# A change to a kernel

A Trainium2 kernel in Tile for eight cores. Each change is traced through the code before it is run; then its result is given, and at the end why.

## The inputs

From the reference program:

~~~python
kernel_name = 'mk_adaln_d1_jaxref_r8_27b5dc'
~~~

The reference program's inputs, by name, type and shape, before any split over the cores:

~~~text
L0_attn_x: bfloat16 [2, 2048, 256]
L0_attn_Wq: bfloat16 [256, 256]
L0_attn_bq: bfloat16 [256]
L0_attn_Wk: bfloat16 [256, 256]
L0_attn_bk: bfloat16 [256]
L0_attn_Wv: bfloat16 [256, 256]
L0_attn_bv: bfloat16 [256]
L0_attn_Wg: bfloat16 [256, 256]
L0_attn_bg: bfloat16 [256]
L0_attn_Wo: bfloat16 [256, 256]
L0_attn_bo: bfloat16 [256]
L0_ffn_W_up: bfloat16 [1024, 256]
L0_ffn_W_gate: bfloat16 [1024, 256]
L0_ffn_W_down: bfloat16 [256, 1024]
L0_c: bfloat16 [2, 256]
L0_wmod: bfloat16 [256, 1536]
~~~

## The kernel

This version passes the check below.

~~~python
import numpy as np
import ml_dtypes
from concourse import mybir, bass
from concourse.libnrt import PhysicalAddress, get_dma_mask_from_physical, logical_to_physical_core_id
A = mybir.AluOpType
F = mybir.ActivationFunctionType
AX = mybir.AxisListType
BF = mybir.dt.bfloat16
F32 = mybir.dt.float32
NT = 4
D = 256
DE = 1024
def input_shard_spec():
    eight = ("core_a", "core_b", "hbm")
    return {
        "L0_attn_x": ("core_a", ("core_b", "hbm"), None),
        "L0_ffn_W_up": (eight, None),
        "L0_ffn_W_gate": (eight, None),
        "L0_ffn_W_down": (None, eight),
        "L0_c": ("core_a", None),
    }
def _static_table():
    p = np.arange(128)
    eye = np.eye(128, dtype=np.float32)
    blk = (p[:, None] // 16 == p[None, :] // 16).astype(np.float32)
    hsel = (p[:, None] // 16 == np.arange(8)[None, :]).astype(np.float32)
    m136 = np.concatenate([blk, hsel], axis=1)
    return np.concatenate([eye, m136, m136], axis=1).astype(ml_dtypes.bfloat16)
def _core_table():
    inv_freq = 1.0 / 10000.0 ** (np.arange(0, 16, 2, dtype=np.float32) / 16)
    tabs = []
    for r in range(8):
        t = (r % 4) * 512 + np.arange(4)[None, :] * 128 + np.arange(128)[:, None]
        ang = t[:, :, None].astype(np.float32) * inv_freq[None, None, :].astype(np.float32)
        cos, sin = np.cos(ang), np.sin(ang)
        cosr = np.repeat(cos, 2, axis=2)
        sinr = np.stack([sin, -sin], axis=-1).reshape(128, 4, 16)
        mask = np.array([1.0 if (q // 4 == r // 4 and q < r) else 0.0 for q in range(8)], np.float32)
        tabs.append(
            np.concatenate(
                [cosr.reshape(128, 64), sinr.reshape(128, 64), np.broadcast_to(mask, (128, 8))], axis=1
            )
        )
    return np.stack(tabs).astype(ml_dtypes.bfloat16)
def kernel(tc, ins, outs):
    nc = tc.nc
    V, S, G, T = nc.vector, nc.scalar, nc.gpsimd, nc.tensor
    out = outs[0]
    x = ins["L0_attn_x"]
    stat_d = nc.inline_tensor(_static_table(), name="stat_tab")
    core_d = nc.inline_tensor(_core_table(), name="core_tab")
    groups = [list(range(8))]
    with (
        tc.sbuf_pool(name="sb", bufs=1) as sb,
        tc.sbuf_pool(name="wk", bufs=2) as wk,
        tc.psum_pool(name="pt", bufs=2) as pt,
        tc.psum_pool(name="pm", bufs=4) as pm,
        tc.psum_pool(name="pa", bufs=2) as pa,
        tc.manual_schedule(),
    ):
        X = [sb.tile([128, 2, D], BF, name=f"X{pr}") for pr in range(2)]
        xt = lambda j: X[j // 2][:, j % 2, :]
        stat = sb.tile([128, 400], BF, name="stat")
        core = sb.tile([128, 136], BF, name="core")
        wraw = {n: sb.tile([128, 2, D], BF, name=f"raw{n}") for n in "kvgqo"}
        wT = {n: sb.tile([128, 2, D], BF, name=f"wT{n}") for n in "kvgqo"}
        wsh = [sb.tile([128, D], BF, name=f"wsh{i}") for i in range(3)]
        wmodA = sb.tile([128, 2, 512], BF, name="wmodA")
        wmodB = sb.tile([128, 2, 1024], BF, name="wmodB")
        brow = [sb.tile([128, D], BF, name=f"brow{i}") for i in range(4)]
        bocol = sb.tile([128, 2], BF, name="bocol")
        crow = sb.tile([1, D], BF, name="crow")
        part_all = sb.tile([128, 8, 4], F32, name="part_all")
        wall = sb.tile([128, 8, 2 * D], BF, name="wall")
        wdall = sb.tile([128, 8, D], BF, name="wdall")
        s_all = sb.tile([128, 8, 48], F32, name="s_all")
        every = [sb.tile([128, 8, D], BF, name=f"every{j}") for j in range(NT)]
        ident = stat[:, 0:128]
        mask = stat[:, 128:400].rearrange("p (h e) -> p h e", h=2)
        cosT = core[:, 0:64].rearrange("p (t e) -> p t e", t=NT)
        sinT = core[:, 64:128].rearrange("p (t e) -> p t e", t=NT)
        rmask = core[:, 128:136]
        xr = x[:, :, :].rearrange("o (t p) d -> p (o t) d", p=128)
        wm = ins["L0_wmod"][:, :].rearrange("(b p) n -> p b n", p=128)
        def load_w(n, key):
            nc.sync.dma_start(out=wraw[n][:], in_=ins[key][:, :].rearrange("(b p) d -> p b d", p=128))
        def load_b(i, key):
            nc.sync.dma_start(out=brow[i][0:1, :], in_=ins[key][:].rearrange("(o d) -> o d", o=1))
        def clear(j):
            G.memset(every[j][:].bitcast(F32), 0.0)
        ones = sb.tile([128, 128], BF, name="ones")
        V.memset(ones[:], 1.0)
        zt = sb.tile([128, 512], BF, name="zt")
        V.memset(zt[:], 0.0)
        dum = sb.tile([128, 8], F32, name="dum")
        V.memset(dum[:], 0.0)
        for i in range(4):
            V.memset(brow[i][:], 0.0)
        pid = nc.scalar.partition_id()
        nc.sync.dma_start(out=X[0][:], in_=xr[:, 0:2, :])
        nc.sync.dma_start(out=crow[:], in_=ins["L0_c"][:, :])
        nc.sync.dma_start(out=X[1][:], in_=xr[:, 2:4, :])
        nc.gpsimd.dma_start(out=stat[:], in_=stat_d[:, :])
        nc.gpsimd.dma_start(out=wsh[0][:], in_=ins["L0_ffn_W_up"][:, :])
        nc.gpsimd.dma_start(out=wsh[1][:], in_=ins["L0_ffn_W_gate"][:, :])
        nc.gpsimd.dma_start(
            out=wsh[2][:].rearrange("p (b e) -> p b e", b=2),
            in_=ins["L0_ffn_W_down"][:, :].rearrange("(b p) e -> p b e", p=128),
        )
        load_w("k", "L0_attn_Wk")
        nc.sync.dma_start(out=wmodA[:], in_=wm[:, :, 0:512])
        load_b(0, "L0_attn_bk")
        load_w("v", "L0_attn_Wv")
        load_b(1, "L0_attn_bv")
        load_w("q", "L0_attn_Wq")
        nc.sync.dma_start(out=wmodB[:], in_=wm[:, :, 512:1536])
        load_b(3, "L0_attn_bq")
        load_w("g", "L0_attn_Wg")
        load_b(2, "L0_attn_bg")
        load_w("o", "L0_attn_Wo")
        S.activation(dum[:, 4:5], dum[:, 0:1], F.Exp)
        onesf = sb.tile([128, 128], F32, name="onesf")
        V.memset(onesf[:], 1.0)
        twos = sb.tile([128, 128], BF, name="twos")
        V.memset(twos[:], 2.0)
        nhalf = sb.tile([128, 2], F32, name="nhalf")
        V.memset(nhalf[:], -0.5)
        vaug = [sb.tile([128, 2, 2, 136], BF, name=f"vaug{pr}") for pr in range(2)]
        for pr in range(2):
            V.memset(vaug[pr][:, :, :, 128:136], 1.0)
        s_loc = sb.tile([128, 48], F32, name="s_loc")
        V.memset(s_loc[:, 34:48], 0.0)
        part = sb.tile([128, 4], F32, name="part")
        V.memset(part[:, 3:4], 0.0)
        def warm(n):
            ps = pm.tile([128, 512], F32, name="mm")
            for _ in range(n):
                T.matmul(ps[:], zt[:, 0:128], zt[:], start=True, stop=True)
        warm(4)
        first = tc.collective(replica_groups=groups, shared_outs=[part_all[:], wall[:], wdall[:], s_all[:]], sems=4)
        cc = first.__enter__()
        sems = cc.sems
        def bcast(i, dst, src):
            inc = cc.remote_dma_broadcast_einops(dst, src, remote_sem=sems[i], repeat="R p f -> S p R f")
            cc.wait_inc(sems[i], inc, acquire=[dst])
        def stats(k, js):
            sts = []
            mv = wk.tile([128, 2, 2], F32, name=f"mv{k}")
            for i, src in enumerate(js):
                st = wk.tile([128, 6], F32, name=f"bnst{i}")
                V.bn_stats(st[:], src)
                sts.append(st)
            for i, st in enumerate(sts):
                V.bn_aggr(mv[:, i, :], st[:])
            ve = wk.tile([128, 2], F32, name="ve")
            V.tensor_scalar(ve[:], mv[:, :, 1], 1e-5, None, A.add)
            rs = wk.tile([128, 2], F32, name=f"rs{k}")
            if k == 0:
                G.tensor_tensor(rs[:], ve[:], nhalf[:], A.pow)
                return mv, rs
            nm = wk.tile([128, 2], F32, name="nm")
            V.tensor_scalar(nm[:], mv[:, :, 0], -1.0, None, A.mult)
            G.tensor_tensor(rs[:], ve[:], nhalf[:], A.pow)
            nmr = wk.tile([128, 2], F32, name="nmr")
            G.tensor_tensor(nmr[:], nm[:], rs[:], A.mult)
            return mv, rs, nmr
        csp = pt.tile([128, 2], F32, name="tp")
        for b in range(2):
            T.matmul(csp[:, b : b + 1], crow[0:1, b * 128 : (b + 1) * 128], ones[0:1, 0:1], start=True, stop=True)
        cth = wk.tile([128, 2], F32, name="cth")
        S.activation(cth[:], csp[:], F.Tanh, scale=0.5)
        nc.scalar.dma_start(out=core[:], in_=core_d[bass.ds(pid, 1), :, :].rearrange("o p f -> p (o f)"))
        warm(3)
        st0 = stats(0, [xt(0), xt(1)])
        chalf = wk.tile([128, 2], F32, name="chalf")
        V.tensor_scalar(chalf[:], csp[:], 0.5, None, A.mult)
        csil = sb.tile([128, 2], BF, name="csil")
        V.scalar_tensor_tensor(csil[:], cth[:], 1.0, chalf[:], A.add, A.mult)
        def part_abs(i):
            junk = wk.tile([128, D], BF, name="junk")
            S.activation(junk[:], wsh[i][:], F.Abs, accum_out=part[:, i : i + 1])
        part_abs(0)
        part_abs(1)
        st1 = stats(0, [xt(2), xt(3)])
        def mod_cols(w, offs):
            ps = pt.tile([128, len(offs)], F32, name="tp")
            for i, off in enumerate(offs):
                for b in range(2):
                    T.matmul(ps[:, i : i + 1], w[:, b, off : off + 128], csil[:, b : b + 1], start=(b == 0), stop=(b == 1))
            return ps
        def transpose_w(src, dst, eng):
            ps = pm.tile([128, 2, D], BF, name="mm")
            for eb in range(2):
                for db in range(2):
                    T.transpose(ps[:, db, eb * 128 : (eb + 1) * 128], src[:, eb, db * 128 : (db + 1) * 128], ident)
            if eng is S:
                S.activation(dst[:], ps[:], F.Copy)
            else:
                V.tensor_copy(dst[:], ps[:])
        def xnorm(st, i, src):
            mv, rs = st[0], st[1]
            xn = wk.tile([128, D], BF, name=f"xn{i}")
            V.tensor_scalar(xn[:], src, mv[:, i, 0:1], rs[:, i : i + 1], A.subtract, A.mult)
            return xn
        def xnorm_act(st, i, src):
            xn = wk.tile([128, D], BF, name=f"xn{i}")
            S.activation(xn[:], src, F.Identity, scale=st[1][:, i : i + 1], bias=st[2][:, i : i + 1])
            return xn
        def norm_mod(xns, modc, dst, eng=S):
            ps = []
            for db in range(2):
                p = pt.tile([128, 256], BF, name="tp")
                for i in range(2):
                    T.transpose(p[:, i * 128 : (i + 1) * 128], xns[i][:, db * 128 : (db + 1) * 128], ident)
                ps.append(p)
            V.tensor_scalar(dst[0][:], ps[0][:], modc[:, 2:3], modc[:, 0:1], A.mult, A.add)
            if eng is S:
                S.activation(dst[1][:], ps[1][:], F.Identity, scale=modc[:, 3:4], bias=modc[:, 1:2])
            else:
                V.tensor_scalar(dst[1][:], ps[1][:], modc[:, 3:4], modc[:, 1:2], A.mult, A.add)
        def bias_mm(i):
            ps = pm.tile([128, 2, D], F32, name="mm")
            T.matmul(ps[:], ones[:], brow[i][:].unsqueeze(1).to_broadcast([128, 2, D]), start=True, stop=False)
            return ps
        hT = [[sb.tile([128, 256], BF, name=f"hT{pr}{db}") for db in range(2)] for pr in range(2)]
        def project(ps, n, pr):
            for db in range(2):
                for jj in range(2):
                    T.matmul(
                        ps[:, jj, :], hT[pr][db][:, jj * 128 : (jj + 1) * 128], wT[n][:, db, :],
                        start=False, stop=(db == 1 and jj == 1),
                    )
        v4 = lambda t: t[:].rearrange("p t (h e) -> p t h e", h=16)
        r2 = lambda t: t[:].rearrange("p t (f e) -> p (t f) e", e=2)
        def tab(t, pr):
            return t[:, 2 * pr : 2 * pr + 2, :].unsqueeze(2).to_broadcast([128, 2, 16, 16])
        def feat_tile(nm):
            return wk.tile([128, 2, D], BF, name=nm)
        def evac(ps):
            kb = feat_tile("kb")
            S.activation(kb[:], ps[:], F.Copy)
            return kb
        def rope_c(kb, pr):
            kc = feat_tile("kc")
            V.tensor_tensor(v4(kc), v4(kb), tab(cosT, pr), A.mult)
            return kc
        def rope_s(kb, pr):
            ks = feat_tile("ks")
            V.tensor_tensor(v4(ks), v4(kb), tab(sinT, pr), A.mult)
            return ks
        def rope_r(kc, ks):
            kr = feat_tile("kr")
            V.tensor_tensor(r2(kr), r2(kc), r2(ks)[:, :, ::-1], A.add)
            return kr
        def neg_part(kr):
            mn = feat_tile("mn")
            V.tensor_scalar(mn[:], kr[:], 0.0, None, A.min)
            return mn
        def exp_part(mn):
            ex = feat_tile("ex")
            S.activation(ex[:], mn[:], F.Exp)
            return ex
        def elu_stt(kr, ex, dst):
            V.scalar_tensor_tensor(dst[:], kr[:], 0.0, ex[:], A.max, A.add)
        kf = [sb.tile([128, 2, D], BF, name=f"kf{pr}") for pr in range(2)]
        qf = [sb.tile([128, 2, D], BF, name=f"qf{pr}") for pr in range(2)]
        th = [sb.tile([128, 2, D], BF, name=f"th{pr}") for pr in range(2)]
        xa = [xnorm(st0, i, xt(i)) for i in range(2)]
        transpose_w(wraw["k"], wT["k"], S)
        mps = mod_cols(wmodA, (0, 128, 256, 384))
        modc = sb.tile([128, 4], F32, name="modc")
        V.tensor_copy(modc[:, 0:2], mps[:, 0:2])
        V.tensor_scalar(modc[:, 2:4], mps[:, 2:4], 1.0, None, A.add)
        norm_mod(xa, modc, hT[0])
        xb = [xnorm(st1, i, xt(2 + i)) for i in range(2)]
        part_abs(2)
        bcast(1, part_all[:], part[:])
        nc.gpsimd.dma_start(out=bocol[:], in_=ins["L0_attn_bo"][:].rearrange("(b p) -> p b", p=128))
        for j in range(NT):
            clear(j)
        kp0 = bias_mm(0)
        project(kp0, "k", 0)
        kb0 = evac(kp0)
        norm_mod(xb, modc, hT[1], V)
        transpose_w(wraw["v"], wT["v"], S)
        kp1 = bias_mm(0)
        project(kp1, "k", 1)
        kb1 = evac(kp1)
        kc0 = rope_c(kb0, 0)
        ks0 = rope_s(kb0, 0)
        kr0 = rope_r(kc0, ks0)
        kc1 = rope_c(kb1, 1)
        mn0 = neg_part(kr0)
        ks1 = rope_s(kb1, 1)
        kr1 = rope_r(kc1, ks1)
        mn1 = neg_part(kr1)
        vp = [bias_mm(1), bias_mm(1)]
        for pr in range(2):
            project(vp[pr], "v", pr)
        S.activation(vaug[0][:, :, :, 0:128], vp[0][:].rearrange("p t (h e) -> p t h e", h=2), F.Copy)
        ex0 = exp_part(mn0)
        S.activation(vaug[1][:, :, :, 0:128], vp[1][:].rearrange("p t (h e) -> p t h e", h=2), F.Copy)
        ex1 = exp_part(mn1)
        elu_stt(kr0, ex0, kf[0])
        tps = pt.tile([128, 32], F32, name="tp")
        T.matmul(tps[:], onesf[:], part_all[:].rearrange("p r f -> p (r f)"), start=True, stop=True)
        mps2 = mod_cols(wmodB, (256, 384, 512, 640, 0, 128, 768, 896))
        transpose_w(wraw["q"], wT["q"], S)
        transpose_w(wraw["g"], wT["g"], S)
        elu_stt(kr1, ex1, kf[1])
        warm(4)
        ssb = [sb.tile([128, 2, 136], BF, name=f"ssb{c}") for c in range(8)]
        def chunk_mm(c):
            ps = pm.tile([128, 2, 136], F32, name="mm")
            full, half = (c + 1) // 2, (c + 1) % 2
            for j in range(full):
                for hg in range(2):
                    T.matmul(
                        ps[:, hg, :], kf[j // 2][:, j % 2, hg * 128 : (hg + 1) * 128], vaug[j // 2][:, j % 2, hg, :],
                        start=(j == 0 and hg == 0), stop=(j == full - 1 and hg == 1 and not half),
                    )
            if half:
                for hg in range(2):
                    T.matmul(
                        ps[:, hg, :], kf[full // 2][0:64, full % 2, hg * 128 : (hg + 1) * 128],
                        vaug[full // 2][0:64, full % 2, hg, :], start=(full == 0 and hg == 0), stop=(hg == 1),
                    )
            return ps
        def chunk_direct(c):
            ps = chunk_mm(c)
            V.tensor_tensor(ssb[c][:], ps[:], mask, A.mult)
        raw = {}
        def chunk_evac(c):
            S.activation(raw[c][0][:], raw[c][1][:], F.Copy)
        def chunk_mask(c):
            G.tensor_tensor(ssb[c][:], raw[c][0][:], mask, A.mult)
        def chunk_pool(c, now=True):
            raw[c] = (sb.tile([128, 2, 136], BF, name=f"sraw{c}"), chunk_mm(c))
            if now:
                chunk_evac(c)
                chunk_mask(c)
        tot = wk.tile([128, 4], F32, name="tot")
        V.tensor_reduce(tot[:], tps[:].rearrange("p (r f) -> p f r", f=4), AX.X, A.add)
        modc2 = sb.tile([128, 8], F32, name="modc2")
        V.tensor_copy(modc2[:], mps2[:])
        scl = sb.tile([128, 4], F32, name="scl")
        V.tensor_scalar(scl[:], tot[:], 1.0 / (DE * D), 1e-8, A.mult, A.add)
        gcol = modc2[:, 4:8]
        gabs = wk.tile([128, 4], F32, name="gabs")
        V.scalar_tensor_tensor(gabs[:], gcol, -1.0, gcol, A.mult, A.max)
        gsg = wk.tile([128, 4], F32, name="gsg")
        V.tensor_scalar(gsg[:], gcol, 0.0, -0.5, A.is_ge, A.add)
        thr = sb.tile([128, 8], F32, name="thr")
        V.tensor_scalar(thr[:, 0:4], scl[:], 0.5, None, A.mult)
        V.tensor_scalar(thr[:, 4:8], scl[:], -0.5, None, A.mult)
        hg = wk.tile([128, 4], F32, name="hg")
        V.scalar_tensor_tensor(hg[:], gabs[:], 0.25, gsg[:], A.max, A.mult)
        V.tensor_scalar(modc2[:, 2:4], modc2[:, 2:4], 1.0, None, A.add)
        chunk_direct(7)
        V.tensor_reduce(
            s_loc[:, 0:32].rearrange("p (h e) -> p h e", h=2),
            ssb[7][:, :, 0:128].rearrange("p h (n e) -> p h e n", e=16),
            AX.X, A.add,
        )
        V.tensor_reduce(s_loc[:, 32:34], ssb[7][:, :, 128:136], AX.X, A.add)
        bcast(0, s_all[:], s_loc[:])
        wpn = [[sb.tile([128, D], BF, name=f"wpn{i}{sg}") for sg in "pn"] for i in range(3)]
        def tern(i):
            V.tensor_scalar(wpn[i][0][:], wsh[i][:], thr[:, i : i + 1], None, A.is_gt)
            V.tensor_scalar(wpn[i][1][:], wsh[i][:], thr[:, 4 + i : 5 + i], -1.0, A.is_lt, A.mult)
        def tern_transpose(iis, pay, dst, sem):
            ps = pm.tile([128, len(iis), 2, 128], F32, name="mm")
            last = (iis[-1], 1, 1)
            for k, i in enumerate(iis):
                for b in range(2):
                    for sg in range(2):
                        T.matmul(
                            ps[:, k, b, :], wpn[i][sg][:, b * 128 : (b + 1) * 128], ident,
                            start=(k == 0 and b == 0 and sg == 0), stop=((i, b, sg) == last),
                        )
            return lambda: (
                S.activation(pay[:], ps[:].rearrange("p i b e -> p (i b e)"), F.Copy),
                bcast(sem, dst[:], pay[:]),
            )
        tern(0)
        sgd = wk.tile([128, 1], F32, name="sgd")
        G.tensor_tensor(sgd[:], scl[:, 1:2], scl[:, 2:3], A.mult)
        hgs = wk.tile([128, 6], F32, name="hgs")
        G.tensor_tensor(hgs[:, 4:6], hg[:, 2:4], sgd[:].to_broadcast([128, 2]), A.mult)
        G.tensor_tensor(hgs[:, 0:2], hg[:, 0:2], bocol[:], A.mult)
        G.tensor_tensor(hgs[:, 2:4], hg[:, 0:2], onesf[:, 0:2], A.mult)
        qp0 = bias_mm(3)
        project(qp0, "q", 0)
        qb0 = evac(qp0)
        qp1 = bias_mm(3)
        project(qp1, "q", 1)
        qb1 = evac(qp1)
        qc0 = rope_c(qb0, 0)
        qs0 = rope_s(qb0, 0)
        qc1 = rope_c(qb1, 1)
        qr0 = rope_r(qc0, qs0)
        qs1 = rope_s(qb1, 1)
        qn0 = neg_part(qr0)
        qr1 = rope_r(qc1, qs1)
        qn1 = neg_part(qr1)
        for c in range(4):
            chunk_pool(c)
        qe0 = exp_part(qn0)
        gp0 = bias_mm(2)
        project(gp0, "g", 0)
        S.activation(th[0][:], gp0[:], F.Tanh, scale=0.5)
        qe1 = exp_part(qn1)
        chunk_pool(4, False)
        chunk_pool(5, False)
        gp1 = bias_mm(2)
        project(gp1, "g", 1)
        sm = wk.tile([128, 8, 34], F32, name="sm")
        V.tensor_tensor(sm[:], s_all[:, :, 0:34], rmask.unsqueeze(2).to_broadcast([128, 8, 34]), A.mult)
        elu_stt(qr0, qe0, qf[0])
        spre = wk.tile([128, 34], F32, name="spre")
        V.tensor_reduce(spre[:], sm[:].rearrange("p r f -> p f r"), AX.X, A.add)
        sprev = sb.tile([128, 2, 136], BF, name="sprev")
        V.tensor_tensor(
            sprev[:, :, 0:128].rearrange("p h (n e) -> p h n e", e=16),
            mask[:, :, 0:128].rearrange("p h (n e) -> p h n e", e=16),
            spre[:, 0:32].rearrange("p (h e) -> p h e", h=2).unsqueeze(2).to_broadcast([128, 2, 8, 16]),
            A.mult,
        )
        V.tensor_tensor(
            sprev[:, :, 128:136], mask[:, :, 128:136], spre[:, 32:34].unsqueeze(2).to_broadcast([128, 2, 8]), A.mult
        )
        tern(1)
        elu_stt(qr1, qe1, qf[1])
        qT = [sb.tile([128, 2, 2, 128], BF, name=f"qT{pr}") for pr in range(2)]
        def q_transpose(pr):
            ps = pt.tile([128, 2, 2, 128], BF, name="tp")
            for jj in range(2):
                for hg_ in range(2):
                    T.transpose(ps[:, jj, hg_, :], qf[pr][:, jj, hg_ * 128 : (hg_ + 1) * 128], ident)
            S.activation(qT[pr][:], ps[:], F.Copy)
        dg = sb.tile([128, 6, 128], BF, name="dg")
        def make_dg(a, b):
            G.tensor_tensor(
                dg[:, a:b, :], ident.unsqueeze(1).to_broadcast([128, b - a, 128]),
                hgs[:, a:b].unsqueeze(2).to_broadcast([128, b - a, 128]), A.mult,
            )
        make_dg(0, 4)
        x2 = [sb.tile([128, D], F32, name=f"x2{j}") for j in range(NT)]
        wd = [sb.tile([128, 2, D], BF, name=f"wd{k}") for k in range(4)]
        gbs = sb.tile([128, D], BF, name="gbs")
        def wd_scale(k, e):
            e.tensor_tensor(
                wd[k][:], wdall[:, 2 * k : 2 * k + 2, :], gbs[:].unsqueeze(1).to_broadcast([128, 2, D]), A.mult
            )
        def att_local(j):
            ps = pa.tile([128, 2, 136], F32, name="acc")
            for cc_ in range(2):
                sl = slice(cc_ * 64, cc_ * 64 + 64)
                for h_ in range(2):
                    T.matmul(
                        ps[sl, h_, :], qT[j // 2][:, j % 2, h_, sl], ssb[2 * j + cc_][:, h_, :],
                        start=(h_ == 0), stop=False,
                    )
            return ps
        def att_carry(j, ps):
            for h_ in range(2):
                T.matmul(ps[:, h_, :], qT[j // 2][:, j % 2, h_, :], sprev[:, h_, :], start=False, stop=(h_ == 1))
        def att_rden(pss):
            dens, rds = [], []
            for ps in pss:
                den = wk.tile([128, 2, 8], F32, name="den")
                V.tensor_scalar(den[:], ps[:, :, 128:136], 1e-6, None, A.add)
                dens.append(den)
            for den in dens:
                rd = wk.tile([128, 2, 8], F32, name="rd")
                V.reciprocal(rd[:], den[:])
                rds.append(rd)
            return rds
        def att_norm(pss, rds):
            o1s = []
            for ps, rd in zip(pss, rds):
                o1 = wk.tile([128, 2, 128], BF, name="o1")
                V.tensor_tensor(
                    o1[:].rearrange("p h (n e) -> p h n e", e=16),
                    ps[:, :, 0:128].rearrange("p h (n e) -> p h n e", e=16),
                    rd[:].unsqueeze(3).to_broadcast([128, 2, 8, 16]),
                    A.mult,
                )
                o1s.append(o1)
            return o1s
        def att_gate(js, o1s):
            ogs = []
            for j, o1 in zip(js, o1s):
                og = wk.tile([128, D], BF, name="og")
                V.tensor_tensor(og[:], th[j // 2][:, j % 2, :], o1[:].rearrange("p h e -> p (h e)"), A.mult)
                ogs.append(og)
            return list(zip(o1s, ogs))
        def og_transpose(og, eng=S, pool=pt):
            o1, tho = og
            p = pool.tile([128, 2, 128], F32, name="tp" if pool is pt else "acc")
            for b in range(2):
                T.matmul(p[:, b, :], o1[:, b, :], ident, start=(b == 0), stop=False)
                T.matmul(p[:, b, :], tho[:, b * 128 : (b + 1) * 128], ident, start=False, stop=(b == 1))
            oT = wk.tile([128, 2, 128], BF, name="oT")
            if eng is S:
                S.activation(oT[:], p[:], F.Copy)
            else:
                V.tensor_copy(oT[:], p[:])
            return oT
        def res_mm(j, n=0):
            po = pm.tile([128, D], F32, name="mm")
            for _ in range(n):
                T.matmul(po[:], zt[:, 0:128], zt[:, 0:D], start=True, stop=True)
            T.matmul(po[:], twos[:], dg[:, 0:2, :], start=True, stop=False)
            T.matmul(po[:], ident, xt(j), start=False, stop=False)
            return po
        def att_out(j, po, oT):
            for b in range(2):
                T.matmul(po[:], oT[:, b, :], wT["o"][:, b, :], start=False, stop=(b == 1))
        h2 = [[sb.tile([128, 256], BF, name=f"h2{pr}{db}") for db in range(2)] for pr in range(2)]
        ysb = [sb.tile([128, D], BF, name=f"y{j}") for j in range(NT)]
        orr = out[:, :, :].rearrange("b (q t p) d -> p t (b q) d", p=128, t=NT)
        chunk_evac(4)
        q_transpose(0)
        chunk_mask(4)
        chunk_pool(6, False)
        chunk_evac(5)
        chunk_mask(5)
        chunk_evac(6)
        chunk_mask(6)
        make_dg(4, 6)
        S.activation(th[1][:], gp1[:], F.Tanh, scale=0.5)
        a0 = att_local(0)
        a1 = att_local(1)
        att_carry(0, a0)
        att_carry(1, a1)
        ps = pm.tile([128, 2, D], F32, name="mm")
        for db in range(2):
            for eb in range(2):
                T.matmul(
                    ps[:, db, eb * 128 : (eb + 1) * 128], wraw["o"][:, eb, db * 128 : (db + 1) * 128], dg[:, 2 + eb, :],
                    start=(db == 0 and eb == 0), stop=(db == 1 and eb == 1),
                )
        S.activation(wT["o"][:], ps[:], F.Copy)
        wpay = sb.tile([128, 2 * D], BF, name="wpay")
        tern_transpose((0, 1), wpay, wall, 2)()
        q_transpose(1)
        og0, og1 = att_gate((0, 1), att_norm((a0, a1), att_rden((a0, a1))))
        c0 = res_mm(0)
        c1 = res_mm(1)
        oT0 = og_transpose(og0, S, pa)
        oT1 = og_transpose(og1, V, pa)
        tern(2)
        att_out(0, c0, oT0)
        att_out(1, c1, oT1)
        S.activation(dum[:, 5:6], dum[:, 0:1], F.Silu)
        a2 = att_local(2)
        att_carry(2, a2)
        a3 = att_local(3)
        att_carry(3, a3)
        wpayd = sb.tile([128, D], BF, name="wpayd")
        send_down = tern_transpose((2,), wpayd, wdall, 3)
        gr = pm.tile([128, D], F32, name="mm")
        T.matmul(gr[:], twos[:], dg[:, 4:6, :], start=True, stop=True)
        st0 = stats(1, [c0[:], c1[:]])
        warm(3)
        S.activation(x2[1][:], c1[:], F.Copy)
        send_down()
        S.activation(gbs[:], gr[:], F.Copy)
        rds = att_rden((a2, a3))
        xa = [xnorm_act(st0, 0, c0[:]), xnorm(st0, 1, x2[1][:])]
        o1s = att_norm((a2, a3), rds)
        wd_scale(2, G)
        wd_scale(3, G)
        S.activation(x2[0][:], c0[:], F.Copy)
        c2 = res_mm(2)
        c3 = res_mm(3)
        norm_mod(xa, modc2, h2[0])
        og2, og3 = att_gate((2, 3), o1s)
        def gather(j):
            recv = fin.sems[j]
            for arm in tc.SwitchCoreId([mybir.EngineType.Pool], n=512):
                rank = arm.logical % 8
                root = logical_to_physical_core_id(arm.logical - rank, arm.node_id_4)
                pa = PhysicalAddress.from_phys(root, node_id=arm.node_id_4)
                fin.remote_dma(
                    every[j][:, rank, :], ysb[j][:], remote_sem=recv, pid=pa.pnc, routing_id=pa.rid,
                    dma_engine_mask=get_dma_mask_from_physical(int(arm) % 128, root),
                )
                if rank == 0:
                    n = sum(
                        bin(
                            get_dma_mask_from_physical(
                                logical_to_physical_core_id(arm.logical + r, arm.node_id_4), root
                            )
                        ).count("1")
                        for r in range(8)
                    )
                    fin.wait_inc(recv, n, acquire=[every[j][:]])
        def up_gate(j, blocks):
            nb = len(blocks)
            pu = pm.tile([128, nb, 128], F32, name="mm")
            pg = pm.tile([128, nb, 128], F32, name="mm")
            for k, p in enumerate((pu, pg)):
                for i, r in enumerate(blocks):
                    w4 = wall[:, r, 0:512].rearrange("p (i b e) -> p i b e", i=2, b=2)
                    for b in range(2):
                        T.matmul(
                            p[:, i, :], w4[:, k, b, :], h2[j // 2][b][:, (j % 2) * 128 : (j % 2) * 128 + 128],
                            start=(b == 0), stop=(b == 1),
                        )
            sl_ = wk.tile([128, nb, 128], BF, name=f"sl{nb}")
            S.activation(sl_[:], pu[:], F.Silu, scale=scl[:, 0:1])
            return nb, pg, sl_
        def hidden(nb, pg, sl_):
            hd = wk.tile([128, nb, 128], BF, name=f"hd{nb}")
            V.tensor_tensor(hd[:], pg[:], sl_[:], A.mult)
            return hd
        yps = {}
        def down(j, blocks, hd):
            if blocks[0] == 0:
                yps[j] = pa.tile([128, D], F32, name="acc")
            for i, r in enumerate(blocks):
                T.matmul(yps[j][:], hd[:, i, :], wd[r // 2][:, r % 2, :], start=(r == 0), stop=(r == 7))
            if blocks[-1] == 7:
                V.tensor_tensor(ysb[j][:], yps[j][:], x2[j][:], A.add)
                gather(j)
                nc.sync.dma_start(out=orr[:, j, :, :], in_=every[j][:])
        units = [(j, blocks) for j in range(NT) for blocks in ((0, 1, 2, 3), (4, 5, 6, 7))]
        units[-1:] = [(NT - 1, (4, 5)), (NT - 1, (6, 7))]
        prev = None
        for n, (j, blocks) in enumerate(units):
            ug = up_gate(j, blocks)
            if n == 3:
                norm_mod(xb, modc2, h2[1])
            hd = hidden(*ug)
            if n == 0:
                oT2 = og_transpose(og2, S, pa)
                oT3 = og_transpose(og3, S, pa)
                wd_scale(0, V)
                wd_scale(1, V)
            if n == len(units) - 2:
                tail = (j, blocks, hd)
                continue
            if n == 1:
                att_out(2, c2, oT2)
                att_out(3, c3, oT3)
                st1 = stats(1, [c2[:], c3[:]])
                S.activation(x2[2][:], c2[:], F.Copy)
                S.activation(x2[3][:], c3[:], F.Copy)
                first.__exit__(None, None, None)
                second = tc.collective(replica_groups=groups, shared_outs=[e[:] for e in every], sems=4)
                fin = second.__enter__()
            if n == 2:
                xb = [xnorm(st1, i, x2[2 + i][:]) for i in range(2)]
            if prev is not None:
                down(*prev)
            prev = (j, blocks, hd)
        down(*tail)
        down(*prev)
        second.__exit__(None, None, None)
~~~

## The check

Each version is built for the chip and then run in the instruction-level simulator with its race detector on. The run must end, and the outputs must be finite and agree with the reference within bounds. A version can fail by a data race, a semaphore race, a deadlock, NaN or inf, wrong values, a read of memory that it has not written, or a refusal by the build. The simulator fills memory that was never written with NaN and refuses most reads of bytes that still belong to an earlier tile. Tile gives a tile its slot at its first write; tiles of one tag take their slots in the order in which the code first writes them, while other ready work may be reordered; a deadlock over slots is found when the kernel is built.

## Change 1, to the kernel above

~~~diff
--- before.py
+++ after.py
@@ -125,6 +125,8 @@
         V.memset(twos[:], 2.0)
         nhalf = sb.tile([128, 2], F32, name="nhalf")
         V.memset(nhalf[:], -0.5)
+        none1 = sb.tile([128, 1], F32, name="none1")
+        V.memset(none1[:], -1.0)
         vaug = [sb.tile([128, 2, 2, 136], BF, name=f"vaug{pr}") for pr in range(2)]
         for pr in range(2):
             V.memset(vaug[pr][:, :, :, 128:136], 1.0)
@@ -180,7 +182,6 @@
             junk = wk.tile([128, D], BF, name="junk")
             S.activation(junk[:], wsh[i][:], F.Abs, accum_out=part[:, i : i + 1])
         part_abs(0)
-        part_abs(1)
         st1 = stats(0, [xt(2), xt(3)])
         def mod_cols(w, offs):
             ps = pt.tile([128, len(offs)], F32, name="tp")
@@ -248,25 +249,25 @@
             ks = feat_tile("ks")
             V.tensor_tensor(v4(ks), v4(kb), tab(sinT, pr), A.mult)
             return ks
-        def rope_r(kc, ks):
-            kr = feat_tile("kr")
-            V.tensor_tensor(r2(kr), r2(kc), r2(ks)[:, :, ::-1], A.add)
-            return kr
-        def neg_part(kr):
-            mn = feat_tile("mn")
-            V.tensor_scalar(mn[:], kr[:], 0.0, None, A.min)
-            return mn
-        def exp_part(mn):
+        def rope_begin(kc):
+            ps = pm.tile([128, 2, D], F32, name="mm")
+            T.matmul(ps[:], ident, ones[:].unsqueeze(1).to_broadcast([128, 4, 128]), start=True, stop=False)
+            T.matmul(ps[:], ident, kc[:], start=False, stop=False)
+            return ps
+        def rope_end(ps, ks):
+            T.matmul(ps[:], ident, r2(ks)[:, :, ::-1], start=False, stop=True)
+        def feat_exp(ps):
             ex = feat_tile("ex")
-            S.activation(ex[:], mn[:], F.Exp)
+            S.activation(ex[:], ps[:], F.Exp, bias=none1[:])
             return ex
-        def elu_stt(kr, ex, dst):
-            V.scalar_tensor_tensor(dst[:], kr[:], 0.0, ex[:], A.max, A.add)
+        def feat(ps, ex, dst):
+            V.scalar_tensor_tensor(dst[:], ex[:], 1.0, ps[:], A.min, A.max)
         kf = [sb.tile([128, 2, D], BF, name=f"kf{pr}") for pr in range(2)]
         qf = [sb.tile([128, 2, D], BF, name=f"qf{pr}") for pr in range(2)]
         th = [sb.tile([128, 2, D], BF, name=f"th{pr}") for pr in range(2)]
         xa = [xnorm(st0, i, xt(i)) for i in range(2)]
         transpose_w(wraw["k"], wT["k"], S)
+        part_abs(1)
         mps = mod_cols(wmodA, (0, 128, 256, 384))
         modc = sb.tile([128, 4], F32, name="modc")
         V.tensor_copy(modc[:, 0:2], mps[:, 0:2])
@@ -286,29 +287,32 @@
         kp1 = bias_mm(0)
         project(kp1, "k", 1)
         kb1 = evac(kp1)
+        transpose_w(wraw["q"], wT["q"], S)
         kc0 = rope_c(kb0, 0)
         ks0 = rope_s(kb0, 0)
-        kr0 = rope_r(kc0, ks0)
+        ky0 = rope_begin(kc0)
+        rope_end(ky0, ks0)
         kc1 = rope_c(kb1, 1)
-        mn0 = neg_part(kr0)
         ks1 = rope_s(kb1, 1)
-        kr1 = rope_r(kc1, ks1)
-        mn1 = neg_part(kr1)
-        vp = [bias_mm(1), bias_mm(1)]
-        for pr in range(2):
-            project(vp[pr], "v", pr)
+        ke0 = feat_exp(ky0)
+        vp = [None, None]
+        vp[0] = bias_mm(1)
+        project(vp[0], "v", 0)
         S.activation(vaug[0][:, :, :, 0:128], vp[0][:].rearrange("p t (h e) -> p t h e", h=2), F.Copy)
-        ex0 = exp_part(mn0)
+        ky1 = rope_begin(kc1)
+        rope_end(ky1, ks1)
+        ke1 = feat_exp(ky1)
+        feat(ky0, ke0, kf[0])
+        vp[1] = bias_mm(1)
+        project(vp[1], "v", 1)
         S.activation(vaug[1][:, :, :, 0:128], vp[1][:].rearrange("p t (h e) -> p t h e", h=2), F.Copy)
-        ex1 = exp_part(mn1)
-        elu_stt(kr0, ex0, kf[0])
+        feat(ky1, ke1, kf[1])
         tps = pt.tile([128, 32], F32, name="tp")
         T.matmul(tps[:], onesf[:], part_all[:].rearrange("p r f -> p (r f)"), start=True, stop=True)
         mps2 = mod_cols(wmodB, (256, 384, 512, 640, 0, 128, 768, 896))
-        transpose_w(wraw["q"], wT["q"], S)
-        transpose_w(wraw["g"], wT["g"], S)
-        elu_stt(kr1, ex1, kf[1])
-        warm(4)
+        qp0 = bias_mm(3)
+        project(qp0, "q", 0)
+        qb0 = evac(qp0)
         ssb = [sb.tile([128, 2, 136], BF, name=f"ssb{c}") for c in range(8)]
         def chunk_mm(c):
             ps = pm.tile([128, 2, 136], F32, name="mm")
@@ -382,41 +386,37 @@
                 S.activation(pay[:], ps[:].rearrange("p i b e -> p (i b e)"), F.Copy),
                 bcast(sem, dst[:], pay[:]),
             )
+        qp1 = bias_mm(3)
+        project(qp1, "q", 1)
+        qb1 = evac(qp1)
+        transpose_w(wraw["g"], wT["g"], S)
+        chunk_pool(0)
+        qc0 = rope_c(qb0, 0)
+        qs0 = rope_s(qb0, 0)
+        chunk_pool(1)
+        qc1 = rope_c(qb1, 1)
+        qs1 = rope_s(qb1, 1)
+        qy0 = rope_begin(qc0)
+        rope_end(qy0, qs0)
+        qe0 = feat_exp(qy0)
+        chunk_pool(2)
+        qy1 = rope_begin(qc1)
+        rope_end(qy1, qs1)
+        qe1 = feat_exp(qy1)
+        chunk_pool(3)
         tern(0)
+        feat(qy0, qe0, qf[0])
+        feat(qy1, qe1, qf[1])
+        gp0 = bias_mm(2)
+        project(gp0, "g", 0)
         sgd = wk.tile([128, 1], F32, name="sgd")
         G.tensor_tensor(sgd[:], scl[:, 1:2], scl[:, 2:3], A.mult)
         hgs = wk.tile([128, 6], F32, name="hgs")
         G.tensor_tensor(hgs[:, 4:6], hg[:, 2:4], sgd[:].to_broadcast([128, 2]), A.mult)
         G.tensor_tensor(hgs[:, 0:2], hg[:, 0:2], bocol[:], A.mult)
         G.tensor_tensor(hgs[:, 2:4], hg[:, 0:2], onesf[:, 0:2], A.mult)
-        qp0 = bias_mm(3)
-        project(qp0, "q", 0)
-        qb0 = evac(qp0)
-        qp1 = bias_mm(3)
-        project(qp1, "q", 1)
-        qb1 = evac(qp1)
-        qc0 = rope_c(qb0, 0)
-        qs0 = rope_s(qb0, 0)
-        qc1 = rope_c(qb1, 1)
-        qr0 = rope_r(qc0, qs0)
-        qs1 = rope_s(qb1, 1)
-        qn0 = neg_part(qr0)
-        qr1 = rope_r(qc1, qs1)
-        qn1 = neg_part(qr1)
-        for c in range(4):
-            chunk_pool(c)
-        qe0 = exp_part(qn0)
-        gp0 = bias_mm(2)
-        project(gp0, "g", 0)
-        S.activation(th[0][:], gp0[:], F.Tanh, scale=0.5)
-        qe1 = exp_part(qn1)
-        chunk_pool(4, False)
-        chunk_pool(5, False)
-        gp1 = bias_mm(2)
-        project(gp1, "g", 1)
         sm = wk.tile([128, 8, 34], F32, name="sm")
         V.tensor_tensor(sm[:], s_all[:, :, 0:34], rmask.unsqueeze(2).to_broadcast([128, 8, 34]), A.mult)
-        elu_stt(qr0, qe0, qf[0])
         spre = wk.tile([128, 34], F32, name="spre")
         V.tensor_reduce(spre[:], sm[:].rearrange("p r f -> p f r"), AX.X, A.add)
         sprev = sb.tile([128, 2, 136], BF, name="sprev")
@@ -430,7 +430,6 @@
             sprev[:, :, 128:136], mask[:, :, 128:136], spre[:, 32:34].unsqueeze(2).to_broadcast([128, 2, 8]), A.mult
         )
         tern(1)
-        elu_stt(qr1, qe1, qf[1])
         qT = [sb.tile([128, 2, 2, 128], BF, name=f"qT{pr}") for pr in range(2)]
         def q_transpose(pr):
             ps = pt.tile([128, 2, 2, 128], BF, name="tp")
@@ -520,14 +519,14 @@
         h2 = [[sb.tile([128, 256], BF, name=f"h2{pr}{db}") for db in range(2)] for pr in range(2)]
         ysb = [sb.tile([128, D], BF, name=f"y{j}") for j in range(NT)]
         orr = out[:, :, :].rearrange("b (q t p) d -> p t (b q) d", p=128, t=NT)
-        chunk_evac(4)
         q_transpose(0)
-        chunk_mask(4)
-        chunk_pool(6, False)
-        chunk_evac(5)
-        chunk_mask(5)
-        chunk_evac(6)
-        chunk_mask(6)
+        S.activation(th[0][:], gp0[:], F.Tanh, scale=0.5)
+        chunk_pool(4)
+        q_transpose(1)
+        chunk_pool(5)
+        gp1 = bias_mm(2)
+        project(gp1, "g", 1)
+        chunk_pool(6)
         make_dg(4, 6)
         S.activation(th[1][:], gp1[:], F.Tanh, scale=0.5)
         a0 = att_local(0)
@@ -544,7 +543,6 @@
         S.activation(wT["o"][:], ps[:], F.Copy)
         wpay = sb.tile([128, 2 * D], BF, name="wpay")
         tern_transpose((0, 1), wpay, wall, 2)()
-        q_transpose(1)
         og0, og1 = att_gate((0, 1), att_norm((a0, a1), att_rden((a0, a1))))
         c0 = res_mm(0)
         c1 = res_mm(1)
~~~

### Trace

1. The diff in order.
 - Adds `none1`, a [128,1] F32 tile set to -1.0 on Vector.
 - Moves `part_abs(1)` from before `st1` to after `transpose_w(wraw["k"], ...)`.
 - Replaces `rope_r`, `neg_part`, `exp_part` and `elu_stt` by `rope_begin`, `rope_end`, `feat_exp` and `feat`. The sum moves into a pm tile of tag "mm"; tags "kr" and "mn" vanish.
 - Rewrites the key block, with `transpose_w(wraw["q"])` earlier and `vp[0]`, `vp[1]` separated.
 - Puts `qp0` before the chunk code; removes `transpose_w` g and `warm(4)` there.
 - Puts `qp1`, the g transpose, chunks 0 to 3 and the q features around `tern(0)`, and deletes the old q block and the old chunk 4 and 5 matmuls.
 - Removes `elu_stt(qr1, ...)` after `tern(1)`.

2. Is the new formula the old one? Old: max(y,0) + exp(min(y,0)). New: the PSUM tile holds 1+y, `bias=none1[:]` gives exp(y), and `feat` computes max(min(exp(y),1), 1+y). For y=2: min(7.39,1)=1 and max(1,3)=3; the old gives 2+1=3. For y=-1: max(0.368,0)=0.368; the old gives 0+0.368. Since exp(y) ≥ 1+y the two agree everywhere. The sum is now kept in FP32, which does not lose accuracy.

3. Is the PSUM sum built correctly? `rope_begin` multiplies `ident` by `ones` broadcast to [128,4,128], 512 columns of 1, with `start=True`; `kc` follows, then the swapped `ks` with `stop=True`. The tile is 2·256·4 = 2048 bytes, one bank. The Trainium skill's PSUM page says the first flagged matmul clears the bank's bits and later ones accumulate. All three write all 512 columns, so 1+kc+swap(ks) results. No other group shares the bank while the tile lives.

4. Are the operands legal? The moving shapes [128,4,128] and [128,256,2] differ from the output [128,2,256] but hold 512 elements each. `res_mm` likewise sends `dg[:, 0:2, :]`, [128,2,128], into a [128,256] output, so equal counts are what that path needs. The reversed inner pair is a step of -1 along the free dimension; partitions still come from dim 0. The Trainium skill does not forbid a negative step on the moving operand. `feat` reads one PSUM tensor (`ps`) and one SBUF tensor (`ex`), within Vector's limit of one PSUM input. `feat_exp` has an F32 per-partition bias. These stand, with a little doubt left on the negative step.

5. Who writes the new or moved reads? `none1` is memset near `nhalf`, before any `feat_exp`. `ident` comes from the `stat` DMA, `ones` from an early memset. `part[:, 1:2]` is now written after the k transpose, still before `bcast(1, part_all[:], part[:])`; `part[:, 3:4]` keeps its memset. `wT["q"]` is written before `qp0`, and `wT["g"]` before `project(gp0, "g", 0)`. `vaug`'s columns 128:136 are memset early. Every one has a writer in front.

6. Does the "mm" tag, four slots, stall? Key part in order: `kp0` is freed by `kb0`, the v transpose by its copy, `kp1` by `kb1`, the q transpose by its copy. Then `ky0` is live; `vp[0]` makes two and is freed by the `vaug[0]` copy; `ky1` makes two again; `feat(ky0, ...)` frees one; `vp[1]` makes two; both end with their copy and `feat(ky1, ...)`. The peak is two in code order, three at most if the reads lag.

7. The q part: `qp0` ends with `qb0`, the tile of `chunk_direct(7)` with its masking multiply, `qp1` with `qb1`, the g transpose with its copy, chunks 0 and 1 with their copies. `qy0` is live, chunk 2 makes two and is freed by its evacuation, `qy1` makes two, chunk 3 makes three. `gp0` is the fifth tile counting chunk 2, but chunk 2's evacuation and both `feat` calls stand earlier in the code and none needs `gp0`. So TensorE may pause there, and no cycle forms.

8. The last part: `gp0` stays live until `th[0]`, which now follows `q_transpose(0)` directly. Chunk 4 and chunk 5 come and go; `gp1` plus chunk 6 makes two; `th[1]` frees `gp1` before `a0`. The `wT["o"]` product and `tern_transpose` take their slots afterwards. `chunk_pool` uses `now=True`, so the deleted separate `chunk_evac` and `chunk_mask` calls for 4, 5 and 6 are all included.

9. Tag "tp", two slots: `tps` is read by `tot`, `mps2` by `modc2`, both before `q_transpose(0)`. `q_transpose(1)` is 1024 bytes, copied out by ScalarE before `norm_mod` on h2. `qT[1]` is first read in `att_local(2)`, later.

10. The wk tags, two slots each. "kb": `qb0` takes `kb0`'s slot; `kc0` and `ks0`, its readers, stand earlier. "kc" and "ks": `qc0` and `qs0` wait for the TensorE reads in `rope_begin(kc0)` and `rope_end(ky0, ks0)`, earlier. "ex": `qe0` waits for `feat(ky0, ke0, ...)`, earlier. All waits point back.

11. Does a bank see two engines at once? TensorE ends `ky0`, ScalarE reads it for `ke0`, and Vector's `feat` reads it only with `ke0` complete, as it takes `ex` as input. The three are chained by data. For `qy0` the same holds.

12. Collective order: `bcast` still runs as 1, 0, 2, 3 on semaphores `sems[1]`, `sems[0]`, `sems[2]`, `sems[3]`. Pool now masks chunks 0 to 3 after `bcast(0)` and before `hgs`; these read ScalarE's copies of local matmuls, which stand on TensorE behind the `tps` matmul and so behind the arrivals of `bcast(1)`, which every core sends earlier, so no core's send comes to depend on its own wait. `sm` still reads `s_all` after its acquire.

13. Leftover names: `kr0`, `qr0`, `mn0`, `ex0`, `exp_part`, `elu_stt` are all gone with their uses. SBUF shrinks by two tags of 2 KiB each.

14. Weighing: no fault has been found. The riskiest new access is the TensorE accumulation into `ky0` with `r2(ks)[:, :, ::-1]`; it is closed by the whole-bank start in `rope_begin` and the data chain from `feat_exp` to `feat`. The forecast is a pass, with the reversed moving operand as the remaining risk at build.

Verdict before the run: it passes the check (chance of passing: 86 in 100).

### Result

The version produced NaN or inf.

~~~text
concourse.bass_interp.WorkerFailure: Worker process crashed during simulation: 1 (exit code 1)
Worker 1 raised bass_rust.NonfiniteError: dt.float32@mm_469_set:[[512, 128], [1, 512]]_acted has 217 nonfinite elements, 0.33111572265625%
~~~

## Trying a fix

The message names core worker 1 and 217 nonfinite values in an activation result of [128, 512] F32, 0.33 percent of 65536. The likely line is `S.activation(ex[:], ps[:], F.Exp, bias=none1[:])`: `ky0`, `ky1`, `qy0` and `qy1` have that shape. Each holds 1+y, so the line computes exp(y), which exceeds the FP32 range once y passes about 88.7. The old `neg_part` cut y at 0 before `F.Exp`; the change takes the exponential first and applies `A.min` in `feat` afterwards, too late to keep the intermediate finite. A repair can bound the argument before `F.Exp`. Capping 1+y at 1 inside `feat_exp` gives exp(min(y,0)) and mends all four calls at once, with the PSUM sum kept.

~~~diff
--- before.py
+++ after.py
@@ -259,5 +259,7 @@
         def feat_exp(ps):
             ex = feat_tile("ex")
-            S.activation(ex[:], ps[:], F.Exp, bias=none1[:])
+            mn = wk.tile([128, 2, D], F32, name="mn")
+            V.tensor_scalar(mn[:], ps[:], 1.0, None, A.min)
+            S.activation(ex[:], mn[:], F.Exp, bias=none1[:])
             return ex
         def feat(ps, ex, dst):
~~~

The argument of `F.Exp` is now at most 0, so its result lies between 0 and 1, and `feat` still yields max(exp(min(y,0)), 1+y). The tag "mn" takes 2 slots of 2 KiB, as much as the removed "kr" and "mn" together. Vector waits for each sum, whose matmuls depend only on earlier Vector work. The remaining risk is a fault in the reordered blocks that the overflow hid. Chance of passing: 88 in 100.

The patched version passed the check.

The run confirms that bounding the argument of `F.Exp` in `feat_exp` is enough; the patched version was not run on a chip. It does not show which of the four sums overflowed. The patch removes the nonfinite result that the check refused, and keeps the PSUM sum; by the code, `feat` gave the same finite final features without it. It gives up the change's saving of the Vector minimum and its buffers. "depend only on earlier Vector work" is false: the sums also need `ident` from a DMA and ScalarE's `kb`.

## Why change 1 failed

The rule comes from the message: the simulator refuses a nonfinite result of an activation, even where the next instruction would clip it. Before the change, `V.tensor_scalar(mn[:], kr[:], 0.0, None, A.min)` kept these lines safe.

On a chip only the checker objects: by the code, an inf in `ex` is cut to 1 by the min, and max with 1+y gives the right finite value; not run there.

The trace in hindsight. Step 2 went wrong. It tested y=2 and y=-1 and concluded "Since exp(y) ≥ 1+y the two agree everywhere". That holds for the final value, but the step left out the intermediate result: neither the size of exp(y) for large y nor the inputs' range was considered. The printed diff showed the matter, since it deletes the clamp in `neg_part`. Large features were possible because nothing in the printed code bounds `kc` and `ks` after projection, though their exact values are not printed.

Steps 3 and 4 were sound on the accumulation; the remaining doubt about the reversed operand did not bear out, since the patched version keeps `r2(ks)[:, :, ::-1]` and passes. Step 14 named that accumulation as the riskiest access, when it was the unbounded Exp. The trace reported no fault at all. Step 6's "three at most if the reads lag" is also false: `vp[1]` can take the fourth slot while `ky0`, `vp[0]` and `ky1` still wait for their reads. That is harmless, since the tag has four slots and those reads do not need `vp[1]`.

To carry over. When a change moves a clamp from before an Exp to after it, test the Exp itself at the largest argument its inputs can give, since this check rejects an inf even if the next instruction clips it.
